# A change to a kernel

A Trainium2 kernel in raw Bass. Each change is traced through the code before it is run; then its result is given, and at the end why.

## The inputs

The reference program's inputs, by name, type and shape:

~~~text
x: float32 [32, 128, 128]
cond_256: float32 [32, 32]
L0_cond_Wq: float32 [128, 128]
L0_cond_Wk: float32 [128, 128]
L0_cond_Wv: float32 [128, 128]
L0_cond_Wo: float32 [128, 128]
L0_cond_g1w: float32 [128, 32]
L0_cond_g1b: float32 [128]
L0_cond_b1w: float32 [128, 32]
L0_cond_b1b: float32 [128]
L0_cond_g2w: float32 [128, 32]
L0_cond_g2b: float32 [128]
L0_cond_b2w: float32 [128, 32]
L0_cond_b2b: float32 [128]
L0_cond_gate_w: float32 [512, 128]
L0_cond_hid_w: float32 [512, 128]
L0_cond_out_w: float32 [128, 512]
~~~

## The kernel

This version passes the check below.

~~~python
from contextlib import ExitStack
import concourse.bass as bass
from concourse import mybir
ALU = mybir.AluOpType
ACT = mybir.ActivationFunctionType
AX = mybir.AxisListType
F32 = mybir.dt.float32
F32R = mybir.dt.float32r
BF16 = mybir.dt.bfloat16
EPS = 1e-6
def bass_cond_transformer_block(
    nc: bass.Bass,
    x: bass.AP,
    cond: bass.AP,
    mod_w: bass.AP,
    mod_b: bass.AP,
    attn_w: bass.AP,
    ffn_in_w: bass.AP,
    ffn_out_w: bass.AP,
    out: bass.AP,
):
    L, B, D = x.shape
    DT = cond.shape[0]
    H = 16
    DH = D // H
    HC = ffn_out_w.shape[1]
    NB = 4
    G = B // NB
    W = NB * L
    HQ = 4
    CH = H // HQ
    NK = NB * CH
    NP = 4
    VW = 32
    PARTS = 3
    Q_PART = [0, 0, 0, 1, 1, 2]
    K_PART = [0, 1, 2, 0, 1, 0]
    ROWS = DH * len(Q_PART)
    RAW_ROWS = 96
    SHIFT = RAW_ROWS
    STK = 16 * 2 * len(Q_PART)
    SCALE = float(DH) ** -0.5
    assert D == 128 and L == 128 and W == 512 and B % (2 * NB) == 0 and H * DH == D and HC == 4
    PV_LAG = 2
    RAW_LAG = 3
    OT, TR4, NORM, TRO, OTC, WO, X1 = 5, 7, 8, 9, 10, 10, 11
    XT2, XN2, HI2 = 14, 14, 15
    MS_SLOT, XT1, XN1 = -2, 0, 0
    HI1 = 5
    V_SLOT = -2
    Q_SLOT, QHI, QREST, QMID, QLO = 15, 16, 19, 20, 20
    K_SLOT, KHI, KREST, KMID, KLO = 16, 18, 19, 20, 20
    CT_SLOT, SHIFT_SLOT = 19, 19
    FFN_SLOT = -2
    FFN_LATE = 5
    FIRST_SLOT, LAST_SLOT = -2, 20
    SLOTS = LAST_SLOT - FIRST_SLOT + 1
    HALF = NB // 2
    ctx = ExitStack()
    with ctx:
        def sb(name, shape, dt=F32):
            return ctx.enter_context(nc.sbuf_tensor(name, shape, dt))
        def bank(name):
            return ctx.enter_context(nc.psum_tensor(name, [128, 512], F32))
        def sem(name):
            return ctx.enter_context(nc.semaphore(name))
        cond_s = sb("cond_s", [DT, B])
        mod_w_s = sb("mod_w_s", [DT, 4, D])
        mod_b_s = sb("mod_b_s", [D, 4])
        attn_w_s = sb("attn_w_s", [D, 4, D])
        ffn_in_s = sb("ffn_in_s", [D, 2, HC * 128])
        ffn_out_s = sb("ffn_out_s", [128, HC, D])
        qk_hi = sb("qk_hi", [D, 2, D], F32R)
        qk_lo = sb("qk_lo", [D, 2, D], F32R)
        ffn_hi = sb("ffn_hi", [D, 2, HC * 128], F32R)
        ffn_lo = sb("ffn_lo", [D, 2, HC * 128], F32R)
        mod = sb("mod", [D, 4, B])
        ident = sb("ident", [128, 128])
        mhalf = sb("mhalf", [128, NB])
        ones = sb("ones", [H * NB, L], BF16)
        x_s = sb("x_s", [L, B * D])
        sqx = sb("sqx", [L, NB, D])
        sq1 = sb("sq1", [L, NB])
        ms1 = sb("ms1", [L, NB])
        inv1 = sb("inv1", [L, NB])
        xs1 = sb("xs1", [L, NB, D])
        xn1 = sb("xn1", [D, NB, L])
        xn1_hi = sb("xn1_hi", [D, W], F32R)
        xn1_lo = sb("xn1_lo", [D, W], F32R)
        qp = sb("qp", [D, PARTS, W], BF16)
        kp = sb("kp", [D, PARTS, W], BF16)
        q_rest = sb("q_rest", [D, W])
        k_rest = sb("k_rest", [D, W])
        qs = [sb(f"qs{u}", [128, H, W], BF16) for u in range(2)]
        ks = [sb(f"ks{u}", [128, H, W], BF16) for u in range(2)]
        va = [sb(f"va{u}", [L, NB, H, VW]) for u in range(2)]
        nmax = sb("nmax", [L, 128])
        shift = sb("shift", [H * NB, 2, L], BF16)
        p_s = sb("p_s", [L, NP, HQ * L])
        ot_s = sb("ot_s", [128, 2, CH * L])
        rden = sb("rden", [L, H])
        o_s = sb("o_s", [L, D])
        oT_s = sb("oT_s", [D, L])
        x1 = sb("x1", [L, NB, D])
        sqx1 = sb("sqx1", [L, NB, D])
        ms2 = sb("ms2", [L, NB])
        inv2 = sb("inv2", [L, NB])
        xs2 = sb("xs2", [L, NB, D])
        xn2 = sb("xn2", [D, NB, L])
        xn2_hi = sb("xn2_hi", [D, 2, NB, L], F32R)
        xn2_lo = sb("xn2_lo", [D, 2, NB, L], F32R)
        th = sb("th", [128, 2, W])
        gated = sb("gated", [128, W])
        hT = sb("hT", [128, 2, W])
        resid = sb("resid", [L, 2, NB, D])
        score = [bank("score0"), bank("score1")]
        gate_up = [bank("gate"), bank("up")]
        pv = [bank("pv0"), bank("pv1")]
        ffn_y = pv[1]
        tok = bank("tok")
        small = bank("small")
        def ffn_banks(ch):
            return score if ch == 1 else gate_up
        s_x = [sem("s_xin0"), sem("s_xin1")]
        s_xrest = sem("s_xrest")
        s_modw, s_modb, s_attnw, s_ffnin, s_ffnout = sem("s_modw"), sem("s_modb"), sem("s_attnw"), sem("s_ffnin"), sem("s_ffnout")
        s_stack = [sem("s_stack0"), sem("s_stack1")]
        s_shiftrow = [sem("s_shiftrow0"), sem("s_shiftrow1")]
        s_out = sem("s_out")
        s_ident0, s_ident, s_mhalf, s_nmax0, s_ones, s_table = (sem("s_ident0"), sem("s_ident"), sem("s_mhalf"),
                                                                sem("s_nmax0"), sem("s_ones"), sem("s_table"))
        s_va0 = [sem("s_va00"), sem("s_va01")]
        s_onerows = sem("s_onerows")
        s_zeroq, s_zerok = [sem("s_zeroq0"), sem("s_zeroq1")], [sem("s_zerok0"), sem("s_zerok1")]
        s_modp, s_mod, s_whi, s_wlo = sem("s_modp"), sem("s_mod"), sem("s_whi"), sem("s_wlo")
        s_sq1 = sem("s_sq1")
        s_ms1, s_inv1, s_xs1, s_xt1, s_xn1, s_hi1, s_lo1 = (sem("s_ms1"), sem("s_inv1"), sem("s_xs1"), sem("s_xt1"),
                                                            sem("s_xn1"), sem("s_hi1"), sem("s_lo1"))
        s_v, s_va = sem("s_v"), sem("s_va")
        s_q, s_qhi, s_qrest, s_qmid, s_qlo = sem("s_q"), sem("s_qhi"), sem("s_qrest"), sem("s_qmid"), sem("s_qlo")
        s_k, s_khi, s_krest, s_kmid, s_klo = sem("s_k"), sem("s_khi"), sem("s_krest"), sem("s_kmid"), sem("s_klo")
        s_raw, s_max, s_maxT, s_shi, s_slo = sem("s_raw"), sem("s_max"), sem("s_maxT"), sem("s_shi"), sem("s_slo")
        s_score, s_exp, s_pv, s_ot, s_tr4, s_rden = (sem("s_score"), sem("s_exp"), sem("s_pv"), sem("s_ot"),
                                                     sem("s_tr4"), sem("s_rden"))
        s_o, s_oTp, s_oT, s_wo, s_x1 = sem("s_o"), sem("s_oTp"), sem("s_oT"), sem("s_wo"), sem("s_x1")
        s_ms2, s_inv2, s_xs2, s_xt2, s_xn2, s_hi2, s_lo2 = (sem("s_ms2"), sem("s_inv2"), sem("s_xs2"), sem("s_xt2"),
                                                            sem("s_xn2"), sem("s_hi2"), sem("s_lo2"))
        s_gate, s_up, s_tanh, s_gated, s_h, s_y, s_resid, s_fin = (
            sem("s_gate"), sem("s_up"), sem("s_tanh"), sem("s_gated"), sem("s_h"), sem("s_y"), sem("s_resid"),
            sem("s_fin"))
        def num(g):
            return g[0] * 2 + g[1]
        def plus(g, n):
            return (g[0] + (g[1] + n) // 2, (g[1] + n) % 2)
        def first(g):
            return isinstance(g[0], int) and num(g) == 0
        def cols(g):
            return bass.ds(num(g) * W, W)
        def places(w):
            if isinstance(w[0], int):
                return {0: (HALF, NB), G: (0, HALF)}.get(num(w), (0, NB))
            return 0, NB
        def window_cols(w):
            p0, p1 = places(w)
            return bass.ds(num(w) * W + (p0 - HALF) * D, (p1 - p0) * D)
        def in_window(g, b):
            return (g[1] + (b >= HALF)) % 2, (b + HALF) % NB
        def run_steps(eng, step, rest=None):
            last = (G // 2 - 1, 1)
            step(None, None, None, (0, 0))
            step(None, None, None, (0, 1), v=(0, 0))
            if rest is not None:
                rest()
            step(None, None, (0, 0), None, v=(0, 1))
            step(None, (0, 0), (0, 1), (1, 0))
            step((0, 0), (0, 1), (1, 0), (1, 1), v=(1, 0))
            with eng.Fori(1, G // 2 - 1) as i:
                for u in range(2):
                    step(plus((i, u), -1), (i, u), plus((i, u), 1), plus((i, u), 2), v=plus((i, u), 1))
            step(plus(last, -2), plus(last, -1), last, None, v=last)
            step(plus(last, -1), last, None, None)
            step(last, None, None, None, late=(G // 2, 0))
        def in_slot(p, c, s):
            return ([] if p is None else [(p, s + SLOTS)]) + ([] if c is None else [(c, s)])
        def windows(p, c, late):
            return ([(p, FFN_SLOT)] if p is not None else []) + (
                [(late, FFN_LATE)] if late is not None else [])
        block = ctx.enter_context(nc.Block())
        @block.sync
        def _(sp):
            def ahead(value):
                return value if isinstance(value, int) else sp.compute_val(value)
            def stack_rows(g, n, dst, parts, part_of, part, ready):
                sp.wait_ge(ready, n)
                for r in range(len(part_of)):
                    if part_of[r] == part:
                        sp.dma_start(dst[g[1]][DH * r:DH * r + DH, :, :].rearrange("d h w -> d (h w)"),
                                     parts[:, part, :]).then_inc(s_stack[g[1]], 16)
            def step(p, c, b, a, v=None, late=None):
                stores = []
                for w, _ in windows(p, c, late):
                    p0, p1 = places(w)
                    stores.append((ahead(num(w) * W + (p0 - HALF) * D), (p1 - p0) * D, ahead(num(w) + 1)))
                if c is not None:
                    scores_before, scores_done = ahead(NK * num(c)), ahead(NK * (num(c) + 1))
                if b is not None:
                    b_done = ahead(num(b) + 1)
                if a is not None:
                    a_done = ahead(num(a) + 1)
                for at, width, done in stores:
                    sp.wait_ge(s_fin, done)
                    sp.dma_start(out.rearrange("l b d -> l (b d)")[:, bass.ds(at, width)],
                                 x_s[:, bass.ds(at, width)]).then_inc(s_out, 16)
                if b is not None:
                    if c is not None:
                        sp.wait_ge(s_score, scores_before)
                    sp.wait_ge(s_shi, b_done)
                    sp.dma_start(qs[b[1]][SHIFT:SHIFT + 1, :, :].rearrange("d h w -> d (h w)"),
                                 shift[:, 0, :]).then_inc(s_shiftrow[b[1]], 16)
                    sp.wait_ge(s_slo, b_done)
                    sp.dma_start(qs[b[1]][SHIFT + 1:SHIFT + 2, :, :].rearrange("d h w -> d (h w)"),
                                 shift[:, 1, :]).then_inc(s_shiftrow[b[1]], 16)
                if a is not None:
                    if c is not None:
                        sp.wait_ge(s_score, scores_done)
                    else:
                        sp.wait_ge(s_zeroq[a[1]], 1)
                        sp.wait_ge(s_zerok[a[1]], 1)
                        sp.wait_ge(s_ones, 1)
                        for row in (SHIFT, SHIFT + 1):
                            sp.dma_start(ks[a[1]][row:row + 1, :, :].rearrange("d h w -> d (h w)"),
                                         ones[:]).then_inc(s_onerows, 16)
                    stack_rows(a, a_done, qs, qp, Q_PART, 0, s_qhi)
                    stack_rows(a, a_done, qs, qp, Q_PART, 1, s_qmid)
                    stack_rows(a, a_done, ks, kp, K_PART, 0, s_khi)
                    stack_rows(a, a_done, ks, kp, K_PART, 1, s_kmid)
                    stack_rows(a, a_done, qs, qp, Q_PART, 2, s_qlo)
                    stack_rows(a, a_done, ks, kp, K_PART, 2, s_klo)
            x_cols = x.rearrange("l b d -> l (b d)")
            sp.dma_start(x_s[:, 0:W], x_cols[:, 0:W]).then_inc(s_x[0], 16)
            sp.dma_start(mod_b_s[:], mod_b).then_inc(s_modb, 16)
            sp.dma_start(attn_w_s[:], attn_w).then_inc(s_attnw, 16)
            sp.dma_start(x_s[:, W:2 * W], x_cols[:, W:2 * W]).then_inc(s_x[1], 16)
            sp.dma_start(ffn_in_s[:], ffn_in_w).then_inc(s_ffnin, 16)
            sp.dma_start(ffn_out_s[:], ffn_out_w).then_inc(s_ffnout, 16)
            sp.dma_start(x_s[:, 2 * W:], x_cols[:, 2 * W:]).then_inc(s_xrest, 16)
            run_steps(sp, step)
            sp.wait_ge(s_out, 16 * (G + 1))
        @block.tensor
        def _(pe):
            def split_product(dst, w_hi, w_lo, v_hi, v_lo):
                pe.matmul(dst, w_hi, v_hi, start=True, stop=False)
                pe.matmul(dst, w_hi, v_lo, start=False, stop=False)
                return pe.matmul(dst, w_lo, v_hi, start=False, stop=True)
            def a_transpose(g, c, b):
                pe.wait_ge(s_xs1, num(g) + 1)
                pe.wait_ge(s_xn1, NB * num(g) + b)
                if c is not None and b == 0:
                    pe.wait_ge(s_x1, NB * num(c))
                if c is not None and b == 3:
                    pe.wait_ge(s_x1, NB * num(c) + 1)
                pe.transpose(small[:, 0:L], xs1[:, b, :], ident[:]).then_inc(s_xt1, 1)
            def a_values(g, c):
                pe.wait_ge(s_xn1, NB * (num(g) + 1))
                pe.wait_ge(s_va, num(g))
                if c is not None:
                    pe.wait_ge(s_slo, num(g))
                for b in range(NB):
                    mm = pe.matmul(pv[0][:, b * L:(b + 1) * L], xn1[:, b, :], attn_w_s[:, 2, :], start=True, stop=True)
                mm.then_inc(s_v, 1)
            def a_query(g, c):
                if c is not None:
                    pe.wait_ge(s_exp, NK * (num(c) + 1) - 1)
                else:
                    pe.wait_ge(s_qrest, num(g))
                pe.wait_ge(s_lo1, 2 * (num(g) + 1))
                if first(g):
                    pe.wait_ge(s_wlo, 1)
                split_product(score[0][:], qk_hi[:, 0, :], qk_lo[:, 0, :], xn1_hi[:], xn1_lo[:]).then_inc(s_q, 1)
            def a_key(g, c):
                if c is not None:
                    pe.wait_ge(s_exp, NK * (num(c) + 1))
                else:
                    pe.wait_ge(s_krest, num(g))
                split_product(score[1][:], qk_hi[:, 1, :], qk_lo[:, 1, :], xn1_hi[:], xn1_lo[:]).then_inc(s_k, 1)
            def b_raw(g, p, k):
                b, ch = k // CH, k % CH
                if k == 0:
                    pe.wait_ge(s_stack[g[1]], STK * (g[0] + 1))
                    if p is not None:
                        pe.wait_ge(s_h, HC * (num(p) + 1))
                if k >= 2:
                    pe.wait_ge(s_max, NK * num(g) + k - 1)
                for j in range(HQ):
                    h = ch * HQ + j
                    mm = pe.matmul(gate_up[k % 2][:, j * L:(j + 1) * L], qs[g[1]][0:RAW_ROWS, h, b * L:(b + 1) * L],
                                   ks[g[1]][0:RAW_ROWS, h, b * L:(b + 1) * L], start=True, stop=True)
                mm.then_inc(s_raw, 1)
            def b_maxT(g, c):
                pe.wait_ge(s_max, NK * (num(g) + 1))
                if c is None:
                    pe.wait_ge(s_nmax0, 1)
                    pe.wait_ge(s_va, 2)
                else:
                    pe.wait_ge(s_ot, NB * num(c) + 3)
                pe.transpose(pv[0][:, 0:L], nmax[:], ident[:]).then_inc(s_maxT, 1)
            def c_scores(g, p, k):
                b, ch = k // CH, k % CH
                if k == 0:
                    pe.wait_ge(s_shiftrow[g[1]], 32 * (g[0] + 1))
                    pe.wait_ge(s_exp, NK * num(g))
                    ready = min(num(g) + 2, G) if isinstance(g[0], int) else num(g) + 2
                    pe.wait_ge(s_qrest, ready)
                    pe.wait_ge(s_krest, ready)
                    if first(g):
                        pe.wait_ge(s_onerows, 64)
                    if p is not None:
                        pe.wait_ge(s_h, HC * num(p) + 2)
                if k >= 2:
                    pe.wait_ge(s_exp, NK * num(g) + k - 1)
                for j in range(HQ):
                    h = ch * HQ + j
                    mm = pe.matmul(score[k % 2][:, j * L:(j + 1) * L], ks[g[1]][:, h, b * L:(b + 1) * L],
                                   qs[g[1]][:, h, b * L:(b + 1) * L], start=True, stop=True)
                mm.then_inc(s_score, 1)
            def c_pv(g, p, k):
                b, ch = k // CH, k % CH
                if k == 0:
                    pe.wait_ge(s_va, min(num(g) + 2, G) if isinstance(g[0], int) else num(g) + 2)
                    pe.wait_ge(s_slo, num(g) + 1)
                    pe.wait_ge(s_ot, NB * num(g))
                if k == CH and p is not None:
                    pe.wait_ge(s_fin, num(p) + 1)
                if ch == 0 and b >= 2:
                    pe.wait_ge(s_ot, NB * num(g) + b - 1)
                pe.wait_ge(s_exp, NK * num(g) + k + 1)
                for j in range(HQ):
                    h = ch * HQ + j
                    mm = pe.matmul(pv[b % 2][VW * j:VW * j + VW, ch * L:(ch + 1) * L], va[g[1]][:, b, h, :],
                                   p_s[:, k % NP, j * L:(j + 1) * L], start=True, stop=True)
                mm.then_inc(s_pv, 1)
            def c_tr4(g, b):
                pe.wait_ge(s_ot, NB * num(g) + b + 1)
                pe.wait_ge(s_o, NB * num(g) + b)
                pe.wait_ge(s_xn2, NB * num(g) + max(b - 1, 0))
                for ch in range(CH):
                    mm = pe.transpose(tok[:, ch * 128:(ch + 1) * 128], ot_s[:, b % 2, ch * L:(ch + 1) * L], ident[:])
                mm.then_inc(s_tr4, 1)
            def c_tro(g, b, a):
                pe.wait_ge(s_o, NB * num(g) + b + 1)
                pe.wait_ge(s_x1, NB * num(g) + b)
                if a is not None and b < 2:
                    pe.wait_ge(s_xn1, NB * num(a) + b + 3)
                pe.transpose(small[:, 0:L], o_s[:], ident[:]).then_inc(s_oTp, 1)
            def c_wo(g, b):
                pe.wait_ge(s_oT, NB * num(g) + b + 1)
                pe.matmul(small[:, L:2 * L], oT_s[:], attn_w_s[:, 3, :], start=True, stop=True).then_inc(s_wo, 1)
            def d_xt2(g, b):
                pe.wait_ge(s_xs2, NB * num(g) + b + 1)
                pe.wait_ge(s_o, NB * num(g) + min(b + 2, NB))
                pe.wait_ge(s_xn2, NB * num(g) + b)
                pe.transpose(tok[:, 0:L], xs2[:, b, :], ident[:]).then_inc(s_xt2, 1)
            def d_gate_up(w, c, ch):
                if first(w) and ch == 0:
                    pe.wait_ge(s_wlo, 2)
                if ch == 0:
                    if isinstance(w[0], int):
                        pe.wait_ge(s_lo2, min(NB * num(w) + HALF, NB * G))
                        b_done = min(num(w) + 2, G)
                    else:
                        pe.wait_ge(s_lo2, NB * num(w) + HALF)
                        b_done = num(w) + 2
                    pe.wait_ge(s_max, NK * b_done)
                    pe.wait_ge(s_h, HC * num(w))
                elif ch == 1:
                    ready = min(num(w) + 3, G) if isinstance(w[0], int) else num(w) + 3
                    pe.wait_ge(s_qrest, ready)
                    pe.wait_ge(s_krest, ready)
                    pe.wait_ge(s_exp, min(NK * (num(w) + 1), NK * G) if isinstance(w[0], int) else NK * (num(w) + 1))
                    pe.wait_ge(s_h, HC * num(w))
                else:
                    before = {2: 0, 3: 2}[ch]
                    pe.wait_ge(s_gated, HC * num(w) + before + 1)
                p0, p1 = places(w)
                cs, ns = slice(ch * 128, ch * 128 + 128), slice(p0 * L, p1 * L)
                hi, lo = (x[:, w[1], p0:p1, :].rearrange("d b l -> d (b l)") for x in (xn2_hi, xn2_lo))
                gate, up = ffn_banks(ch)
                split_product(gate[:, ns], ffn_hi[:, 0, cs], ffn_lo[:, 0, cs], hi, lo).then_inc(s_gate, 1)
                if ch > 1:
                    pe.wait_ge(s_h, HC * num(w) + before + 1)
                split_product(up[:, ns], ffn_hi[:, 1, cs], ffn_lo[:, 1, cs], hi, lo).then_inc(s_up, 1)
            def d_out(w, ch):
                if first(w) and ch == 0:
                    pe.wait_ge(s_ffnout, 16)
                if ch == 0:
                    pe.wait_ge(s_ot, min(NB * (num(w) + 1), NB * G) if isinstance(w[0], int) else NB * (num(w) + 1))
                    pe.wait_ge(s_fin, num(w))
                pe.wait_ge(s_h, HC * num(w) + ch + 1)
                p0, p1 = places(w)
                for p in range(p0, p1):
                    mm = pe.matmul(ffn_y[:, p * D:(p + 1) * D], hT[:, ch % 2, p * L:(p + 1) * L], ffn_out_s[:, ch, :],
                                   start=(ch == 0 and p == p0), stop=(ch == HC - 1), skip_group_check=True)
                mm.then_inc(s_y, 1)
            def step(p, c, b, a, v=None, late=None):
                for s in range(FIRST_SLOT, LAST_SLOT + 1):
                    for w, first in windows(p, c, late):
                        if 0 <= s - first < HC:
                            d_gate_up(w, c, s - first)
                    if a is not None and s in range(XT1, XT1 + 4 * NB, 4):
                        a_transpose(a, c, (s - XT1) // 4)
                    if c is not None and 0 <= s < NK:
                        c_scores(c, p, s)
                    if c is not None and 0 <= s - PV_LAG < NK:
                        c_pv(c, p, s - PV_LAG)
                    for w, first in windows(p, c, late):
                        if 0 <= s - first - 1 < HC:
                            d_out(w, s - first - 1)
                    if b is not None and 0 <= s - RAW_LAG < NK:
                        b_raw(b, p, s - RAW_LAG)
                    if v is not None and s == V_SLOT:
                        a_values(v, c)
                    for g, at in in_slot(p, c, s):
                        for n in range(NB):
                            if at == 4 * n + TR4:
                                c_tr4(g, n)
                            if at == 4 * n + TRO:
                                c_tro(g, n, a)
                            if at == 4 * n + WO:
                                c_wo(g, n)
                            if at == 4 * n + XT2:
                                d_xt2(g, n)
                    if b is not None and s == CT_SLOT:
                        b_maxT(b, c)
                    if a is not None and s == Q_SLOT:
                        a_query(a, c)
                    if a is not None and s == K_SLOT:
                        a_key(a, c)
            pe.wait_ge(s_modw, 32)
            for i in range(4):
                mm = pe.matmul(small[:, i * B:(i + 1) * B], mod_w_s[:, i, :], cond_s[:], start=True, stop=True)
            mm.then_inc(s_modp, 1)
            pe.wait_ge(s_mod, 4)
            pe.wait_ge(s_ident, 1)
            run_steps(pe, step)
        @block.scalar
        def _(act):
            def a_norm(g, b):
                act.wait_ge(s_xt1, NB * num(g) + b + 1)
                if b == 0:
                    act.wait_ge(s_v, num(g))
                    act.wait_ge(s_lo1, 2 * num(g))
                act.activation(xn1[:, b, :], small[:, 0:L], ACT.Identity,
                               scale=mod[:, 0, bass.ds(num(g) * NB + b, 1)],
                               bias=mod[:, 1, bass.ds(num(g) * NB + b, 1)]).then_inc(s_xn1, 1)
            def a_values(g, c):
                act.wait_ge(s_v, num(g) + 1)
                if isinstance(g[0], int) and num(g) < 2:
                    act.wait_ge(s_va0[num(g)], 2)
                else:
                    act.wait_ge(s_pv, NK * (num(g) - 1))
                act.activation(va[g[1]][:, :, :, 0:DH].rearrange("l b h d -> l (b h) d"),
                               pv[0][:].rearrange("l (n d) -> l n d", d=DH), ACT.Copy).then_inc(s_va, 1)
            def a_high(g, ready, src, dst, done):
                act.wait_ge(ready, num(g) + 1)
                before = plus(g, -1)
                if not (isinstance(g[0], int) and num(g) == 0):
                    act.wait_ge(s_stack[before[1]], STK * (before[0] + 1))
                act.activation(dst[:, 0, :], src[:], ACT.Copy).then_inc(done, 1)
            def a_middle(g, ready, rest, dst, done):
                act.wait_ge(ready, num(g) + 1)
                act.activation(dst[:, 1, :], rest[:], ACT.Copy).then_inc(done, 1)
            def c_exp(g, k):
                act.wait_ge(s_score, NK * num(g) + k + 1)
                if k == 0:
                    act.wait_ge(s_pv, NK * num(g))
                if k >= NP:
                    act.wait_ge(s_pv, NK * num(g) + k - NP + 1)
                act.activation(p_s[:, k % NP, :], score[k % 2][:], ACT.Exp, scale=SCALE).then_inc(s_exp, 1)
            def c_ot(g, b):
                act.wait_ge(s_pv, NK * num(g) + CH * (b + 1))
                if b >= 2:
                    act.wait_ge(s_tr4, NB * num(g) + b - 1)
                else:
                    act.wait_ge(s_tr4, NB * num(g))
                act.activation(ot_s[:, b % 2, :], pv[b % 2][:], ACT.Copy).then_inc(s_ot, 1)
            def c_oT(g, b):
                act.wait_ge(s_oTp, NB * num(g) + b + 1)
                act.wait_ge(s_wo, NB * num(g) + b)
                act.activation(oT_s[:], small[:, 0:L], ACT.Copy).then_inc(s_oT, 1)
            def d_norm(g, b):
                act.wait_ge(s_xt2, NB * num(g) + b + 1)
                act.wait_ge(s_lo2, NB * num(g))
                act.activation(xn2[:, b, :], tok[:, 0:L], ACT.Identity,
                               scale=mod[:, 2, bass.ds(num(g) * NB + b, 1)],
                               bias=mod[:, 3, bass.ds(num(g) * NB + b, 1)]).then_inc(s_xn2, 1)
            def d_tanh(w, ch):
                act.wait_ge(s_gate, HC * num(w) + ch + 1)
                if ch < 2:
                    act.wait_ge(s_gated, HC * num(w))
                else:
                    act.wait_ge(s_gated, HC * num(w) + ch - 1)
                ns = slice(places(w)[0] * L, places(w)[1] * L)
                act.activation(th[:, ch % 2, ns], ffn_banks(ch)[0][:, ns], ACT.Tanh, scale=0.5).then_inc(s_tanh, 1)
            def step(p, c, b, a, v=None, late=None):
                for s in range(FIRST_SLOT, LAST_SLOT + 1):
                    for w, first in windows(p, c, late):
                        if 0 <= s - first < HC:
                            d_tanh(w, s - first)
                    for g, at in in_slot(p, c, s):
                        for n in range(NB):
                            if at == 4 * n + OTC:
                                c_oT(g, n)
                    if a is not None and s in range(XN1, XN1 + 4 * NB, 4):
                        a_norm(a, (s - XN1) // 4)
                    if c is not None and 0 <= s < NK:
                        c_exp(c, s)
                    for g, at in in_slot(p, c, s):
                        for n in range(NB):
                            if at == 4 * n + OT:
                                c_ot(g, n)
                            if at == 4 * n + XN2:
                                d_norm(g, n)
                    if v is not None and s == V_SLOT:
                        a_values(v, c)
                    if a is not None and s == QHI:
                        a_high(a, s_q, score[0], qp, s_qhi)
                    if a is not None and s == QMID:
                        a_middle(a, s_qrest, q_rest, qp, s_qmid)
                    if a is not None and s == KHI:
                        a_high(a, s_k, score[1], kp, s_khi)
                    if a is not None and s == KMID:
                        a_middle(a, s_krest, k_rest, kp, s_kmid)
            act.dma_start(mod_w_s[:], mod_w).then_inc(s_modw, 16)
            act.dma_start(cond_s[:], cond).then_inc(s_modw, 16)
            act.wait_ge(s_mhalf, 1)
            act.activation(th[:, 0, 0:NB], mhalf[:], ACT.Exp).then_inc(s_table, 1)
            act.wait_ge(s_modp, 1)
            act.wait_ge(s_modb, 16)
            for i in range(4):
                act.activation(mod[:, i, :], small[:, i * B:(i + 1) * B], ACT.Identity,
                               bias=mod_b_s[:, i:i + 1]).then_inc(s_mod, 1)
            act.wait_ge(s_mod, 4)
            run_steps(act, step)
        @block.vector
        def _(dve):
            def a_mean(g, c):
                if c is None:
                    dve.wait_ge(s_x[g[1]], 16)
                else:
                    dve.wait_ge(s_xrest, 16)
                dve.wait_ge(s_ms1, num(g))
                for b in range(NB):
                    xb = x_s[:, bass.ds(num(g) * W + b * D, D)]
                    dve.scalar_tensor_tensor(out=sqx[:, b, :], in0=xb, scalar=1.0 / D, in1=xb, op0=ALU.mult, op1=ALU.mult,
                                             accum_out=sq1[:, b:b + 1]).then_inc(s_sq1, 1)
                dve.wait_ge(s_sq1, NB * (num(g) + 1))
                dve.tensor_scalar(ms1[:], sq1[:], EPS, None, ALU.add).then_inc(s_ms1, 1)
            def a_hi(g, n):
                dve.wait_ge(s_xn1, NB * num(g) + 2 * n + 2)
                if n == 0:
                    dve.wait_ge(s_k, num(g))
                    dve.wait_ge(s_lo1, 2 * num(g))
                dve.tensor_copy(xn1_hi[:, 2 * n * L:2 * (n + 1) * L],
                                xn1[:, 2 * n:2 * n + 2, :].rearrange("d b l -> d (b l)")).then_inc(s_hi1, 1)
            def a_rest(g, src, parts, rest, high, lowest, done):
                dve.wait_ge(high, num(g) + 1)
                dve.wait_ge(lowest, num(g))
                dve.tensor_tensor(rest[:], src[:], parts[:, 0, :], ALU.subtract).then_inc(done, 1)
            def b_max(g, k):
                b, ch = k // CH, k % CH
                dve.wait_ge(s_raw, NK * num(g) + k + 1)
                if k == 0 and first(g):
                    dve.wait_ge(s_nmax0, 1)
                if k == 0:
                    dve.wait_ge(s_maxT, num(g))
                heads = nmax[:, ch * HQ * NB:(ch + 1) * HQ * NB].rearrange("l (j b) -> l j b", b=NB)
                dve.tensor_reduce(heads[:, :, b], gate_up[k % 2][:].rearrange("l (j m) -> l j m", j=HQ),
                                  AX.X, ALU.max, negate=True).then_inc(s_max, 1)
            def b_shift(g):
                dve.wait_ge(s_maxT, num(g) + 1)
                before = plus(g, -1)
                if not (isinstance(g[0], int) and num(g) == 0):
                    dve.wait_ge(s_shiftrow[before[1]], 32 * (before[0] + 1))
                dve.tensor_copy(shift[:, 0, :], pv[0][0:H * NB, 0:L]).then_inc(s_shi, 1)
                dve.wait_ge(s_shi, num(g) + 1)
                dve.tensor_tensor(shift[:, 1, :], pv[0][0:H * NB, 0:L], shift[:, 0, :],
                                  ALU.subtract).then_inc(s_slo, 1)
            def c_norm(g, b):
                dve.wait_ge(s_tr4, NB * num(g) + b + 1)
                heads = tok[:].rearrange("l (h v) -> l h v", v=VW)
                dve.reciprocal(rden[:], heads[:, :, DH]).then_inc(s_rden, 1)
                dve.wait_ge(s_rden, NB * num(g) + b + 1)
                dve.wait_ge(s_oTp, NB * num(g) + b)
                dve.tensor_tensor(o_s[:].rearrange("l (h d) -> l h d", h=H), heads[:, :, 0:DH],
                                  rden[:].unsqueeze(2).to_broadcast([L, H, DH]), ALU.mult).then_inc(s_o, 1)
            def c_x1(g, b):
                dve.wait_ge(s_wo, NB * num(g) + b + 1)
                if b == 0:
                    dve.wait_ge(s_resid, 2 * num(g))
                dve.tensor_tensor(x1[:, b, :], small[:, L:2 * L], x_s[:, bass.ds(num(g) * W + b * D, D)],
                                  ALU.add).then_inc(s_x1, 1)
                dve.wait_ge(s_x1, NB * num(g) + b + 1)
                dve.wait_ge(s_ms2, NB * num(g))
                dve.tensor_tensor_reduce(sqx1[:, b, :], x1[:, b, :], x1[:, b, :], 1.0 / D, EPS, ALU.mult, ALU.add,
                                         ms2[:, b:b + 1]).then_inc(s_ms2, 1)
            def d_hi(g, b):
                dve.wait_ge(s_xn2, NB * num(g) + b + 1)
                if b == HALF:
                    dve.wait_ge(s_up, HC * num(g))
                    dve.wait_ge(s_lo2, NB * num(g) + HALF)
                u, p = in_window(g, b)
                dve.tensor_copy(xn2_hi[:, u, p, :], xn2[:, b, :]).then_inc(s_hi2, 1)
            def d_hidden(w, ch):
                ns = slice(places(w)[0] * L, places(w)[1] * L)
                dve.wait_ge(s_tanh, HC * num(w) + ch + 1)
                dve.wait_ge(s_h, HC * num(w) + ch)
                dve.scalar_tensor_tensor(out=gated[:, ns], in0=th[:, ch % 2, ns], scalar=1.0, in1=ffn_banks(ch)[0][:, ns],
                                         op0=ALU.add, op1=ALU.mult).then_inc(s_gated, 1)
                dve.wait_ge(s_up, HC * num(w) + ch + 1)
                dve.wait_ge(s_gated, HC * num(w) + ch + 1)
                if ch < 2:
                    dve.wait_ge(s_y, HC * num(w))
                else:
                    dve.wait_ge(s_y, HC * num(w) + ch - 1)
                dve.scalar_tensor_tensor(out=hT[:, ch % 2, ns], in0=gated[:, ns], scalar=0.5, in1=ffn_banks(ch)[1][:, ns],
                                         op0=ALU.mult, op1=ALU.mult).then_inc(s_h, 1)
            def d_final(w):
                p0, p1 = places(w)
                dve.wait_ge(s_y, HC * (num(w) + 1))
                if isinstance(w[0], int) and num(w) == G:
                    dve.wait_ge(s_resid, 2 * G)
                else:
                    dve.wait_ge(s_resid, 2 * num(w) + 1)
                dve.tensor_tensor(x_s[:, window_cols(w)], ffn_y[:, p0 * D:p1 * D],
                                  resid[:, w[1], p0:p1, :].rearrange("l b d -> l (b d)"), ALU.add).then_inc(s_fin, 1)
            def setup(g):
                if num(g) == 0:
                    dve.wait_ge(s_attnw, 16)
                    dve.tensor_copy(qk_hi[:], attn_w_s[:, 0:2, :]).then_inc(s_whi, 1)
                dve.memset(qs[g[1]][:].bitcast(F32), 0.0).then_inc(s_zeroq[g[1]], 1)
            def step(p, c, b, a, v=None, late=None):
                for s in range(FIRST_SLOT, LAST_SLOT + 1):
                    if a is not None and s == MS_SLOT:
                        a_mean(a, c)
                        if c is None:
                            setup(a)
                    for g, at in in_slot(p, c, s):
                        for n in range(NB):
                            if at == 4 * n + NORM:
                                c_norm(g, n)
                            if at == 4 * n + X1:
                                c_x1(g, n)
                            if at == 4 * n + HI2:
                                d_hi(g, n)
                    for w, first in windows(p, c, late):
                        if 0 <= s - first < HC:
                            d_hidden(w, s - first)
                        if s == first + HC:
                            d_final(w)
                    if b is not None and 0 <= s - RAW_LAG < NK:
                        b_max(b, s - RAW_LAG)
                    if a is not None and s in (HI1, HI1 + 8):
                        a_hi(a, (s - HI1) // 8)
                    if b is not None and s == SHIFT_SLOT:
                        b_shift(b)
                    if a is not None and s == QREST:
                        a_rest(a, score[0], qp, q_rest, s_qhi, s_qlo, s_qrest)
                    if a is not None and s == KREST:
                        a_rest(a, score[1], kp, k_rest, s_khi, s_klo, s_krest)
            def weights():
                dve.wait_ge(s_ffnin, 16)
                dve.tensor_copy(ffn_hi[:], ffn_in_s[:]).then_inc(s_whi, 1)
            dve.memset(va[0][:], 0.0).then_inc(s_va0[0], 1)
            dve.memset(ones[:], 1.0).then_inc(s_ones, 1)
            dve.wait_ge(s_va0[0], 1)
            dve.memset(va[0][:, :, :, DH:DH + 1], 1.0).then_inc(s_va0[0], 1)
            run_steps(dve, step, weights)
        @block.gpsimd
        def _(pool):
            def a_inv(g):
                pool.wait_ge(s_ms1, num(g) + 1)
                pool.wait_ge(s_xs1, num(g))
                pool.tensor_tensor(inv1[:], ms1[:], mhalf[:], ALU.pow).then_inc(s_inv1, 1)
            def a_scale(g):
                pool.wait_ge(s_inv1, num(g) + 1)
                pool.wait_ge(s_xt1, NB * num(g))
                pool.tensor_tensor(xs1[:], x_s[:, cols(g)].rearrange("l (b d) -> l b d", b=NB),
                                   inv1[:].unsqueeze(2).to_broadcast([L, NB, D]), ALU.mult).then_inc(s_xs1, 1)
            def a_lo(g, n):
                pool.wait_ge(s_hi1, 2 * num(g) + n + 1)
                if n == 0:
                    pool.wait_ge(s_k, num(g))
                at = slice(2 * n * L, 2 * (n + 1) * L)
                pool.tensor_tensor(xn1_lo[:, at], xn1[:, 2 * n:2 * n + 2, :].rearrange("d b l -> d (b l)"),
                                   xn1_hi[:, at].bitcast(F32), ALU.subtract).then_inc(s_lo1, 1)
            def a_lowest(g, rest, parts, mid, done):
                pool.wait_ge(mid, num(g) + 1)
                before = plus(g, -1)
                if not (isinstance(g[0], int) and num(g) == 0):
                    pool.wait_ge(s_stack[before[1]], STK * (before[0] + 1))
                pool.tensor_tensor(parts[:, 2, :], rest[:], parts[:, 1, :], ALU.subtract).then_inc(done, 1)
            def d_inv(g, b):
                pool.wait_ge(s_ms2, NB * num(g) + b + 1)
                pool.wait_ge(s_xs2, NB * num(g))
                pool.tensor_tensor(inv2[:, b:b + 1], ms2[:, b:b + 1], mhalf[:, 0:1], ALU.pow).then_inc(s_inv2, 1)
            def d_scale(g, b):
                pool.wait_ge(s_inv2, NB * num(g) + b + 1)
                pool.wait_ge(s_xt2, NB * num(g))
                pool.tensor_tensor(xs2[:, b, :], x1[:, b, :], inv2[:, b:b + 1].to_broadcast([L, D]),
                                   ALU.mult).then_inc(s_xs2, 1)
            def d_lo(g, b):
                pool.wait_ge(s_hi2, NB * num(g) + b + 1)
                if b == HALF:
                    pool.wait_ge(s_up, HC * num(g))
                u, p = in_window(g, b)
                pool.tensor_tensor(xn2_lo[:, u, p, :], xn2[:, b, :], xn2_hi[:, u, p, :].bitcast(F32),
                                   ALU.subtract).then_inc(s_lo2, 1)
            def d_resid(g, b):
                pool.wait_ge(s_x1, NB * num(g) + b + HALF)
                if b == HALF:
                    pool.wait_ge(s_fin, num(g))
                u, p = in_window(g, b)
                pool.tensor_tensor(resid[:, u, p:p + HALF, :], x1[:, b:b + HALF, :],
                                   x_s[:, bass.ds(num(g) * W + b * D, HALF * D)].rearrange("l (b d) -> l b d", b=HALF),
                                   ALU.add).then_inc(s_resid, 1)
            def step(p, c, b, a, v=None, late=None):
                for s in range(FIRST_SLOT, LAST_SLOT + 1):
                    for g, at in in_slot(p, c, s):
                        for n in range(NB):
                            if at == 4 * n + X1:
                                d_inv(g, n)
                                d_scale(g, n)
                            if at == 4 * n + HI2:
                                d_lo(g, n)
                            if at == 4 * n + X1 + 2 and n % HALF == HALF - 1:
                                d_resid(g, n + 1 - HALF)
                    if a is not None and s == MS_SLOT:
                        a_inv(a)
                        a_scale(a)
                        if first(a):
                            pool.wait_ge(s_whi, 1)
                            pool.tensor_tensor(qk_lo[:], attn_w_s[:, 0:2, :], qk_hi[:].bitcast(F32),
                                               ALU.subtract).then_inc(s_wlo, 1)
                    if a is not None and s in (HI1, HI1 + 8):
                        a_lo(a, (s - HI1) // 8)
                        if first(a) and s > HI1:
                            pool.memset(ks[1][:].bitcast(F32), 0.0).then_inc(s_zerok[1], 1)
                    if a is not None and s == QLO:
                        a_lowest(a, q_rest, qp, s_qmid, s_qlo)
                    if a is not None and s == KLO:
                        a_lowest(a, k_rest, kp, s_kmid, s_klo)
            def rest():
                pool.memset(va[1][:], 0.0).then_inc(s_va0[1], 1)
                pool.wait_ge(s_va0[1], 1)
                pool.memset(va[1][:, :, :, DH:DH + 1], 1.0).then_inc(s_va0[1], 1)
                pool.wait_ge(s_whi, 2)
                pool.tensor_tensor(ffn_lo[:], ffn_in_s[:], ffn_hi[:].bitcast(F32), ALU.subtract).then_inc(s_wlo, 1)
            pool.memset(mhalf[:], -0.5).then_inc(s_mhalf, 1)
            pool.memset(ident[:], 0.0).then_inc(s_ident0, 1)
            pool.memset(nmax[:], 0.0).then_inc(s_nmax0, 1)
            pool.wait_ge(s_ident0, 1)
            pool.affine_select(out=ident[:], in_=ident[:], compare_op=ALU.not_equal, fill=1.0, base=0,
                               pattern=[[-1, 128]], channel_multiplier=1).then_inc(s_ident, 1)
            pool.memset(ks[0][:].bitcast(F32), 0.0).then_inc(s_zerok[0], 1)
            pool.wait_ge(s_mhalf, 1)
            run_steps(pool, step, rest)
def kernel(x, cond_256, L0_cond_Wq, L0_cond_Wk, L0_cond_Wv, L0_cond_Wo, L0_cond_g1w, L0_cond_g1b, L0_cond_b1w,
           L0_cond_b1b, L0_cond_g2w, L0_cond_g2b, L0_cond_b2w, L0_cond_b2b, L0_cond_gate_w, L0_cond_hid_w,
           L0_cond_out_w):
    import numpy as np
    import concourse.bacc as bacc
    from concourse.bass_utils import run_bass_kernel_spmd
    heads, dim = 16, 128
    x, cond = np.asarray(x), np.asarray(cond_256)
    wq, wk, wv, wo = (np.asarray(w) for w in (L0_cond_Wq, L0_cond_Wk, L0_cond_Wv, L0_cond_Wo))
    def dim_head(w):
        return w.reshape(heads, dim // heads, dim).transpose(1, 0, 2).reshape(dim, dim)
    hid = np.asarray(L0_cond_gate_w).shape[0]
    arrays = {
        "x": x.transpose(1, 0, 2),
        "cond": cond.T,
        "mod_w": np.stack([np.asarray(w).T for w in (L0_cond_g1w, L0_cond_b1w, L0_cond_g2w, L0_cond_b2w)], axis=1),
        "mod_b": np.stack([np.asarray(b) for b in (L0_cond_g1b, L0_cond_b1b, L0_cond_g2b, L0_cond_b2b)], axis=1),
        "attn_w": np.stack([dim_head(wq).T, dim_head(wk).T, wv.T, wo.T], axis=1),
        "ffn_in_w": np.stack([np.asarray(L0_cond_gate_w).T, np.asarray(L0_cond_hid_w).T], axis=1),
        "ffn_out_w": np.asarray(L0_cond_out_w).T.reshape(hid // 128, 128, dim).transpose(1, 0, 2),
    }
    arrays = {f"in_{n}": np.ascontiguousarray(a) for n, a in arrays.items()}
    nc = bacc.Bacc("TRN2", target_bir_lowering=False, num_devices=1)
    aps = [nc.dram_tensor(n, a.shape, mybir.dt.from_np(a.dtype), kind="ExternalInput").ap() for n, a in arrays.items()]
    batch, length, _ = x.shape
    out = nc.dram_tensor("out_y", (length, batch, dim), F32, kind="ExternalOutput").ap()
    bass_cond_transformer_block(nc, *aps, out)
    r = run_bass_kernel_spmd(nc, [arrays], core_ids=[0])
    return np.ascontiguousarray(r.results[0]["out_y"].transpose(1, 0, 2))
~~~

## The check

Each version is built for the chip and then run in the instruction-level simulator with its race detector on. The run must end, and the outputs must be finite and agree with the reference within bounds. A version can fail by a data race, a semaphore race, a deadlock, NaN or inf, wrong values, a read of memory that it has not written, or a refusal by the build. The simulator fills memory that was never written with NaN and refuses most reads of bytes that still belong to an earlier tile. The race detector takes semaphore waits and drains, with what follows from them, as order. Queue order serves between TensorE's matmuls and transposes, except in the row-tile case below; on another engine it does not order a compute instruction's write after an earlier compute instruction's read, whatever the distance. It also counts as data races, when nothing orders them, two engines on one PSUM bank and 32-partition quadrant, reads included; two matmuls from different row tiles of one tiling mode into one bank and quadrant; and two Pool instructions in which different Q7 cores both read or both write the same 16 partitions, the cores being counted from each operand's start partition. A wait on an engine's compute instruction covers its earlier compute instructions. Most reads of SBUF or PSUM bytes last written under another tensor's name are refused, padding included.

## Change 1, to the kernel above

~~~diff
--- before.py
+++ after.py
@@ -152,7 +152,9 @@
             return g[0] * 2 + g[1]
         def plus(g, n):
             return (g[0] + (g[1] + n) // 2, (g[1] + n) % 2)
-        def first(g):
+        def xt1_bank(c, b):
+            return tok if c is None and b % 2 else small
+        def is_first(g):
             return isinstance(g[0], int) and num(g) == 0
         def cols(g):
             return bass.ds(num(g) * W, W)
@@ -254,12 +256,12 @@
                 return pe.matmul(dst, w_lo, v_hi, start=False, stop=True)
             def a_transpose(g, c, b):
                 pe.wait_ge(s_xs1, num(g) + 1)
-                pe.wait_ge(s_xn1, NB * num(g) + b)
+                pe.wait_ge(s_xn1, NB * num(g) + (b if c is not None else max(b - 1, 0)))
                 if c is not None and b == 0:
                     pe.wait_ge(s_x1, NB * num(c))
                 if c is not None and b == 3:
                     pe.wait_ge(s_x1, NB * num(c) + 1)
-                pe.transpose(small[:, 0:L], xs1[:, b, :], ident[:]).then_inc(s_xt1, 1)
+                pe.transpose(xt1_bank(c, b)[:, 0:L], xs1[:, b, :], ident[:]).then_inc(s_xt1, 1)
             def a_values(g, c):
                 pe.wait_ge(s_xn1, NB * (num(g) + 1))
                 pe.wait_ge(s_va, num(g))
@@ -274,7 +276,7 @@
                 else:
                     pe.wait_ge(s_qrest, num(g))
                 pe.wait_ge(s_lo1, 2 * (num(g) + 1))
-                if first(g):
+                if is_first(g):
                     pe.wait_ge(s_wlo, 1)
                 split_product(score[0][:], qk_hi[:, 0, :], qk_lo[:, 0, :], xn1_hi[:], xn1_lo[:]).then_inc(s_q, 1)
             def a_key(g, c):
@@ -312,7 +314,7 @@
                     ready = min(num(g) + 2, G) if isinstance(g[0], int) else num(g) + 2
                     pe.wait_ge(s_qrest, ready)
                     pe.wait_ge(s_krest, ready)
-                    if first(g):
+                    if is_first(g):
                         pe.wait_ge(s_onerows, 64)
                     if p is not None:
                         pe.wait_ge(s_h, HC * num(p) + 2)
@@ -361,7 +363,7 @@
                 pe.wait_ge(s_xn2, NB * num(g) + b)
                 pe.transpose(tok[:, 0:L], xs2[:, b, :], ident[:]).then_inc(s_xt2, 1)
             def d_gate_up(w, c, ch):
-                if first(w) and ch == 0:
+                if is_first(w) and ch == 0:
                     pe.wait_ge(s_wlo, 2)
                 if ch == 0:
                     if isinstance(w[0], int):
@@ -390,7 +392,7 @@
                     pe.wait_ge(s_h, HC * num(w) + before + 1)
                 split_product(up[:, ns], ffn_hi[:, 1, cs], ffn_lo[:, 1, cs], hi, lo).then_inc(s_up, 1)
             def d_out(w, ch):
-                if first(w) and ch == 0:
+                if is_first(w) and ch == 0:
                     pe.wait_ge(s_ffnout, 16)
                 if ch == 0:
                     pe.wait_ge(s_ot, min(NB * (num(w) + 1), NB * G) if isinstance(w[0], int) else NB * (num(w) + 1))
@@ -444,12 +446,12 @@
             run_steps(pe, step)
         @block.scalar
         def _(act):
-            def a_norm(g, b):
+            def a_norm(g, c, b):
                 act.wait_ge(s_xt1, NB * num(g) + b + 1)
                 if b == 0:
                     act.wait_ge(s_v, num(g))
                     act.wait_ge(s_lo1, 2 * num(g))
-                act.activation(xn1[:, b, :], small[:, 0:L], ACT.Identity,
+                act.activation(xn1[:, b, :], xt1_bank(c, b)[:, 0:L], ACT.Identity,
                                scale=mod[:, 0, bass.ds(num(g) * NB + b, 1)],
                                bias=mod[:, 1, bass.ds(num(g) * NB + b, 1)]).then_inc(s_xn1, 1)
             def a_values(g, c):
@@ -511,7 +513,10 @@
                             if at == 4 * n + OTC:
                                 c_oT(g, n)
                     if a is not None and s in range(XN1, XN1 + 4 * NB, 4):
-                        a_norm(a, (s - XN1) // 4)
+                        a_norm(a, c, (s - XN1) // 4)
+                        if is_first(a) and s > XN1 + 4 * (NB - 2):
+                            act.activation(qs[1][:].bitcast(F32).rearrange("d h w -> d (h w)"),
+                                           nmax[:, 0:1].to_broadcast([128, H * W // 2]), ACT.Copy).then_inc(s_zeroq[1], 1)
                     if c is not None and 0 <= s < NK:
                         c_exp(c, s)
                     for g, at in in_slot(p, c, s):
@@ -534,6 +539,7 @@
             act.dma_start(cond_s[:], cond).then_inc(s_modw, 16)
             act.wait_ge(s_mhalf, 1)
             act.activation(th[:, 0, 0:NB], mhalf[:], ACT.Exp).then_inc(s_table, 1)
+            act.wait_ge(s_nmax0, 1)
             act.wait_ge(s_modp, 1)
             act.wait_ge(s_modb, 16)
             for i in range(4):
@@ -554,6 +560,7 @@
                     dve.scalar_tensor_tensor(out=sqx[:, b, :], in0=xb, scalar=1.0 / D, in1=xb, op0=ALU.mult, op1=ALU.mult,
                                              accum_out=sq1[:, b:b + 1]).then_inc(s_sq1, 1)
                 dve.wait_ge(s_sq1, NB * (num(g) + 1))
+                dve.wait_ge(s_inv1, num(g))
                 dve.tensor_scalar(ms1[:], sq1[:], EPS, None, ALU.add).then_inc(s_ms1, 1)
             def a_hi(g, n):
                 dve.wait_ge(s_xn1, NB * num(g) + 2 * n + 2)
@@ -569,8 +576,9 @@
             def b_max(g, k):
                 b, ch = k // CH, k % CH
                 dve.wait_ge(s_raw, NK * num(g) + k + 1)
-                if k == 0 and first(g):
+                if k == 0 and is_first(g):
                     dve.wait_ge(s_nmax0, 1)
+                    dve.wait_ge(s_zeroq[1], 1)
                 if k == 0:
                     dve.wait_ge(s_maxT, num(g))
                 heads = nmax[:, ch * HQ * NB:(ch + 1) * HQ * NB].rearrange("l (j b) -> l j b", b=NB)
@@ -633,17 +641,19 @@
                     dve.wait_ge(s_resid, 2 * num(w) + 1)
                 dve.tensor_tensor(x_s[:, window_cols(w)], ffn_y[:, p0 * D:p1 * D],
                                   resid[:, w[1], p0:p1, :].rearrange("l b d -> l (b d)"), ALU.add).then_inc(s_fin, 1)
-            def setup(g):
-                if num(g) == 0:
-                    dve.wait_ge(s_attnw, 16)
-                    dve.tensor_copy(qk_hi[:], attn_w_s[:, 0:2, :]).then_inc(s_whi, 1)
-                dve.memset(qs[g[1]][:].bitcast(F32), 0.0).then_inc(s_zeroq[g[1]], 1)
+            def setup():
+                dve.wait_ge(s_attnw, 16)
+                dve.tensor_copy(qk_hi[:], attn_w_s[:, 0:2, :]).then_inc(s_whi, 1)
+                dve.memset(qs[0][:].bitcast(F32), 0.0).then_inc(s_zeroq[0], 1)
             def step(p, c, b, a, v=None, late=None):
                 for s in range(FIRST_SLOT, LAST_SLOT + 1):
-                    if a is not None and s == MS_SLOT:
+                    if a is not None and s == MS_SLOT and not (c is None and num(a) == 1):
                         a_mean(a, c)
-                        if c is None:
-                            setup(a)
+                    if a is not None and is_first(a):
+                        if s == MS_SLOT:
+                            setup()
+                        if s == MS_SLOT + 1:
+                            a_mean((0, 1), c)
                     for g, at in in_slot(p, c, s):
                         for n in range(NB):
                             if at == 4 * n + NORM:
@@ -734,16 +744,18 @@
                                 d_lo(g, n)
                             if at == 4 * n + X1 + 2 and n % HALF == HALF - 1:
                                 d_resid(g, n + 1 - HALF)
-                    if a is not None and s == MS_SLOT:
+                    if a is not None and s == MS_SLOT and not (c is None and num(a) == 1):
                         a_inv(a)
                         a_scale(a)
-                        if first(a):
+                        if is_first(a):
                             pool.wait_ge(s_whi, 1)
                             pool.tensor_tensor(qk_lo[:], attn_w_s[:, 0:2, :], qk_hi[:].bitcast(F32),
                                                ALU.subtract).then_inc(s_wlo, 1)
                     if a is not None and s in (HI1, HI1 + 8):
                         a_lo(a, (s - HI1) // 8)
-                        if first(a) and s > HI1:
+                        if is_first(a) and s > HI1:
+                            a_inv((0, 1))
+                            a_scale((0, 1))
                             pool.memset(ks[1][:].bitcast(F32), 0.0).then_inc(s_zerok[1], 1)
                     if a is not None and s == QLO:
                         a_lowest(a, q_rest, qp, s_qmid, s_qlo)
~~~

### Trace

1. The diff, hunk by hunk.
   - `first` becomes `is_first`; `xt1_bank(c, b)` gives `tok` for odd b when c is None, else `small`.
   - `a_transpose`: the s_xn1 wait becomes `max(b-1,0)` when c is None; the destination bank may be `tok`.
   - Renames in a_query, c_scores, d_gate_up, d_out.
   - `a_norm` takes c and reads the same bank.
   - ScalarE step: for the first group at b=3, an activation writes qs[1] from a broadcast of `nmax[:, 0:1]`, then increments s_zeroq[1].
   - ScalarE preamble: wait s_nmax0.
   - `a_mean`: new wait s_inv1 >= num(g) before ms1 is written.
   - `b_max`: wait s_zeroq[1] for the first group.
   - `setup` handles only qs[0]; a_mean((0,1)) moves to slot -1 of the first step.
   - Pool: a_inv/a_scale of (0,1) move to the first step, slot 13, before the ks[1] memset.

2. The rename. Inside the step functions, `for w, first in windows(...)` shadows `first` locally. In ScalarE's step, `is_first(a)` is a different name, so it is callable. Pool's step has no such loop. In the vector step `is_first(a)` is likewise safe. Old `first(` calls: a_query, c_scores, d_gate_up, d_out, b_max and Pool's two are all changed. `a` may be symbolic in the loop; is_first tests isinstance first. `num(a) == 1` is guarded by `c is None`, and c None with a present occurs only for (0,0) and (0,1). Names close.

3. Transposes for a=(0,0), c None. b=0: small, s_xn1>=0. b=1: tok, >=0. b=2: small, >=1, which covers the norm of b=0 reading small. b=3: tok, >=2, covering norm b=1. For (0,1): b=0 waits 4, b=1 waits 4, b=2 waits 5, b=3 waits 6. Each bank is free: norm index 5 is the small reader of b=0, index 6 includes tok's b=1.
   Does b=0 on small clash with the preamble? PE wrote `small` mod columns and waits s_mod 4 first. ScalarE reads `small` for b=0 while PE writes `tok` for b=1: different banks.

4. Who else uses tok while c is None? c_tr4, d_xt2 and their readers belong to group p/c. In the steps with c None and a present no c exists. First c_tr4 comes in step(None,(0,0),(0,1),(1,0)); it writes tok after ScalarE read tok at (0,1) b=3 (s_xn1=8). c_tr4(g,0) waits s_ot>=1. c_ot is ScalarE, in order later than a_norm of (0,1) b=3, and a wait on an engine's compute instruction covers its earlier compute instructions. Closed.
   `small` in c_tro/c_wo is still protected as before; in that step a_transpose has c set and uses small.

5. The xs1 reuse. Pool a_scale((0,1)) waits s_inv1>=2 and s_xt1>=4: all four transposes of (0,0) done. Where is it placed: Pool step (0,0), slot 13, after a_lo(.,1), which waits s_hi1>=2. PE a_transpose((0,0),3) waits s_xn1>=2 only; no dependence on Pool beyond s_xs1>=1. No cycle.
   a_inv((0,1)) waits s_ms1>=2 and s_xs1>=1, writes inv1 after a_scale((0,0)) read it, then a_scale reads after s_inv1>=2. Good.

6. DVE: a_mean((0,1)) at slot -1 waits s_x[1], s_ms1>=1, writes sqx and sq1. sq1 WAR with the ms1 tensor_scalar is closed by s_ms1>=1. sqx writes: the earlier write is covered by s_sq1. Then s_sq1>=8, s_inv1>=1, writes ms1. Pool's a_inv((0,0)) waits s_ms1>=1 only. s_inv1 thus reaches 1 without DVE. Previously ms1's overwrite versus Pool's read: was it ordered? For a middle group the s_xn1 chain ordered it; the new wait only adds. For g in the loop: s_inv1>=num(g) is Pool's previous a_inv, issued in the previous step at slot -2. Pool there waits xs1 and s_xt1, with no wait on a later DVE item. In step a=(1,0): s_inv1>=2, Pool finished that in the first step's slot 13. No cycle.
   accum_out pairs: as before.

7. DVE order at the first step: slot -2 a_mean, setup (s_attnw, s_whi=1, memset qs[0]), slot -1 a_mean((0,1)), slot 5 a_hi. Pool slot -2: a_inv, a_scale, then s_whi>=1, which DVE reaches with no Pool wait other than none before it. a_mean((0,1)) needs s_inv1>=1, Pool's first instruction after its memsets. Fine.
   s_whi's second increment in `weights` unchanged; Pool `rest` waits s_whi>=2 after step (0,1).

8. The qs[1] fill. `nmax[:, 0:1]` is written by Pool memset, s_nmax0. ScalarE waits s_nmax0>=1 in the preamble. Value: Copy of 0.0 is 0.0. Shape: qs[1] is [128,16,512] BF16; bitcast F32 gives [128,16,256], rearranged to [128, 4096]; H*W//2 = 4096. Matches. The broadcast is step 0, length 4096, a legal SBUF read, below the 64K free limit. Copy is also a filler function; `ACT.Copy` already appears. Does bitcast of a 3-D AP then rearrange merge? Row stride 256 × 16 is contiguous. Good.
   Does anyone write nmax before ScalarE reads it? b_max's first write is tensor_reduce for (0,0), k=0, with the new wait s_zeroq[1]>=1. Later ones follow on DVE in order after that wait. Closed.

9. Does s_zeroq[1] make a cycle? ScalarE increments it in its first step at slot 12 after a_norm b=3, which needs s_xt1>=4. DVE b_max((0,0),0) occurs in step b=(0,0), much later. Fine. SP waits s_zeroq[a[1]]>=1 for (0,1), then DMAs into qs[1] rows. The initial memset of both halves formerly by DVE; the write/DMA order is through that semaphore. Rows 98..127 of qs[1] read by c_scores against ks[1] rows of zero: written by ScalarE. PE reads qs[1] only after s_stack[1], and in c_scores after s_shiftrow[1] too, both downstream of SP's wait for s_zeroq; in b_raw the s_stack increments follow SP's wait. The shift-row DMA to qs[1] comes on SP later than that wait. For qs[0], setup keeps s_zeroq[0].

10. The condition `s > XN1 + 4*(NB-2)` is s>8 within {0,4,8,12}: only 12. One increment. `s_va0` and s_zerok unchanged; s_zerok[1] now sits after a_scale((0,1)), whose wait s_xt1>=4 has no need of ks[1].

11. PE in step (0,0): between transposes and a_query waits s_lo1>=2, s_wlo>=1. Pool reaches lo1=2 before the moved code. PE transposes of (0,1) wait s_xs1>=2, produced in Pool's slot 13. But Pool step (0,0) then does a_lowest at slot 20, needing s_qmid; the moved code is before that. Could the wait inside a_scale((0,1)) block? a_inv needs s_ms1=2: needs s_x[1] DMA and s_inv1>=1, both available. DVE reaches a_mean((0,1)) before a_hi, so no circle.

12. Pool's neighbours: a_lo writes xn1_lo; a_inv((0,1)) writes inv1 and a_scale writes xs1. In Pool core terms all operands start at partition 0, so cores keep their own partitions. s_xs1 increments reach 2 earlier; `a_inv((1,0))` waits s_xs1>=2 as before. x_s[:, W:2W] read by Pool: DMA s_x[1] is ordered through s_sq1, then s_ms1>=2, then Pool. Good.

13. a_norm for (0,1), b=0 writes xn1[:,0] after s_v>=0+1: s_v>=1 is from a_values((0,0)), and s_lo1>=2. DVE a_hi((0,0),1) read xn1 before lo1=2 via s_hi1. Step (0,1) has v=(0,0), with PE a_values at slot -2 before transposes. Unchanged. In PE a_values waits s_xn1>=4, so PE order puts the transposes after it.

14. PSUM banks in the early steps: ScalarE reading tok columns 0:L while PE writes small, and the reverse. With b=2 into small, ScalarE might read tok for b=1: separate. With b=3 into tok, s_xn1>=2 holds. No shared bank is active. The Trainium skill's page on PSUM makes any two engines on one bank and quadrant a collision, and these waits separate them.

15. Weighing. No step leads to a failure. The riskiest access is ScalarE's read of nmax for qs[1] against the DVE reduce that rewrites nmax, closed by `dve.wait_ge(s_zeroq[1], 1)`; next is tok's reuse by c_tr4, closed through s_ot. The forecast is a pass.

Verdict before the run: it passes the check (chance of passing: 88 in 100).

### Result

The version passed the check.

## Why change 1 passed

A near version failed with a data race:

~~~text
RaceCondition: Single-core race (core 0)
WRITE(ms1) without proper synchronization with prior op READ(ms1) which is Pool instruction #11, but this WRITE is only synchronized with Pool instructions through #4.
Prior Instruction I-5177 :  PL TensorTensor wait:S[s_xs1]>=0 out=[dt.float32@inv1_set:[[4, 128], [1, 4]]] in=[dt.float32@ms1_set:[[4, 128], [1, 4]], dt.float32@mhalf_set:[[4, 128], [1, 4]]] op=AluOpType.pow  update:S[s_inv1]++1
[cut]
~~~

From that version to this one:

~~~diff
--- before.py
+++ after.py
@@ -561,4 +561,5 @@
                                              accum_out=sq1[:, b:b + 1]).then_inc(s_sq1, 1)
                 dve.wait_ge(s_sq1, NB * (num(g) + 1))
+                dve.wait_ge(s_inv1, num(g))
                 dve.tensor_scalar(ms1[:], sq1[:], EPS, None, ALU.add).then_inc(s_ms1, 1)
             def a_hi(g, n):
~~~

The change computes the second group's mean early: `a_mean((0, 1), c)` now runs in the first step, one slot after the first group's. Its last instruction, `dve.tensor_scalar(ms1[:], sq1[:], EPS, None, ALU.add)`, overwrites `ms1`, which Pool's `a_inv` for group (0,0) reads in `pool.tensor_tensor(inv1[:], ms1[:], mhalf[:], ALU.pow)`. The waits on `s_x[1]`, `s_ms1` and `s_sq1` say nothing of that Pool read.

The line that holds is `dve.wait_ge(s_inv1, num(g))`: for group 1 it asks for one increment, and that increment belongs to the very instruction that reads `ms1`.

The near version differs only by lacking this line. Its message names WRITE(ms1) against READ(ms1) by a Pool TensorTensor with `wait:S[s_xs1]>=0`, the first group's `a_inv`. Pool was synchronized only through #4 while the read is #11.

In the kernel before the change, `a_mean((0, 1), c)` ran in the second step, after DVE's `a_hi` of group 0 had waited for `s_xn1`. That count follows `s_xt1`, `s_xs1` and `s_inv1`, so the read was already ordered. The rule, from the check's statement, is that an overwrite needs a wait that covers the other engine's earlier read. The wait cannot deadlock: Pool's first `a_inv` needs only `s_ms1` at 1.

On a chip. No chip run of this version is shown, and a pass in the simulator leaves that open.

The trace in hindsight. Step 6 decided it: it found the new wait and that Pool reaches `s_inv1` 1 without DVE's second mean. Its "the new wait only adds" is true of middle groups; for group (0,1) it is the sole order, which the step left unsaid, and step 15 ranked `nmax` and `tok` as riskier.
Taken literally, step 6's "s_inv1 thus reaches 1 without DVE" is too wide: Pool's first `a_inv` waits for `s_ms1` at 1, which DVE's first mean gives, and only the second mean is not needed.
The pass settles the doubts on `nmax`, `tok` and deadlock in the simulator.

To carry over. When a producer is moved earlier in a raw Bass pipeline, list the cross-engine reads of each single buffer it overwrites, here `ms1`, and check that a wait it now meets covers the last such read; the old order may have come from instructions it has moved ahead of.
